# A change to a kernel

A Trainium2 kernel in Tile. Each change is traced through the code before it is run; then its result is given, and at the end why.

## The inputs

From the reference program:

~~~python
kernel_name = 'mk_adaln_ffn_d1_seqx_r4_c4f3bc'
~~~

The reference program's inputs, by name, type and shape:

~~~text
x: float32 [8, 256, 512]
cond_2048: float32 [8, 512]
L0_cond_W_ih: float32 [512, 1536]
L0_cond_W_hh: float32 [512, 1536]
L0_cond_b_ih: float32 [1536]
L0_cond_b_hh: float32 [1536]
L0_ffn_w_gate: float32 [512, 8]
L0_ffn_w_gate_up: float32 [8, 512, 512]
L0_ffn_w_down: float32 [8, 256, 512]
L0_ffn_w_sh_gate_up: float32 [512, 2048]
L0_ffn_w_sh_down: float32 [1024, 512]
~~~

## The kernel

This version passes the check below. Parts that the changes do not touch are left out, as marked.

~~~python
from collections import deque
from contextlib import ExitStack
import concourse.bass as bass
import concourse.tile as tile
from concourse import mybir
from concourse.masks import make_identity, make_upper_triangular
from concourse._compat import with_exitstack
F32 = mybir.dt.float32
BF16 = mybir.dt.bfloat16
I32 = mybir.dt.int32
AF = mybir.ActivationFunctionType
ALU = mybir.AluOpType
AX = mybir.AxisListType
PSUM = bass.MemoryType.PSUM
P = 128
TS = 16
SC = 4
NS = 2
# ... lines 19 to 35 left out
):
    nc = tc.nc
    B, T, D = x.shape
    G3 = w_ih.shape[1]
    E = w_gate.shape[1]
    IM = w_down.shape[1]
    ISH = w_sh_down.shape[0]
    NQ = D // P
    NB = T // TS
    NSH = ISH // IM
    NF = IM // P
    assert B * TS == P and D == 512 and G3 == 3 * D and IM == 256 and ISH % IM == 0
    NTOK = B * T
    NT = (2 * NTOK - E) // P + E
    NM = NTOK // P
    NW = NQ + NF
    assert NT <= P and E * NW == 2 * 2 * 3 * NQ
    const = ctx.enter_context(tc.tile_pool(name="const", bufs=1))
    wts = ctx.enter_context(tc.tile_pool(name="wts", bufs=1))
    xpool = ctx.enter_context(tc.tile_pool(name="xpool", bufs=3))
    state = ctx.enter_context(tc.tile_pool(name="state", bufs=1))
    two = ctx.enter_context(tc.tile_pool(name="two", bufs=2))
    three = ctx.enter_context(tc.tile_pool(name="three", bufs=3))
    dram = ctx.enter_context(tc.tile_pool(name="dram", bufs=1, space=bass.MemoryType.DRAM))
    ps_gru = ctx.enter_context(tc.tile_pool(name="ps_gru", bufs=1, space=PSUM))
    ps_mm = ctx.enter_context(tc.tile_pool(name="ps_mm", bufs=3, space=PSUM))
    ps_o = ctx.enter_context(tc.tile_pool(name="ps_o", bufs=2, space=PSUM))
    ctx.enter_context(tc.manual_schedule())
    x_tiles = {}
    NG = 4
    turns = [(j, c, slice(32 * j + TS * c, 32 * j + TS * (c + 1))) for j in range(4) for c in range(2)]
    def load_x(k):
        xt = xpool.tile([P, NG, P], F32, tag="x", name=f"x_{k}")
        v = x.rearrange("(g c) t (j m) -> j c t g m", c=2, j=4)
        for j, c, ps in turns:
            nc.sync.dma_start(xt[ps], v[j, c, k * TS : (k + 1) * TS])
        x_tiles[k] = xt
    def load_x_plain(k):
        xt = xpool.tile([P, D], F32, tag="x", name=f"x_{k}")
        nc.sync.dma_start(xt, x[:, k * TS : (k + 1) * TS, :])
        x_tiles[k] = xt
    def by_state(w):
        v = w.rearrange("(j q i) n -> j i q n", j=4, i=32)
        return [(slice(32 * j, 32 * j + 32), v[j]) for j in range(4)]
    we = wts.tile([P, E, NW, D], F32, name="we")
    wih = we[:, E - 2 : E].rearrange("p e w n -> p (e w n)").rearrange("p (q n) -> p q n", q=NQ)
    whh = we[:, E - 4 : E - 2].rearrange("p e w n -> p (e w n)").rearrange("p (q n) -> p q n", q=NQ)
    bias = const.tile([P, G3], F32, name="bias")
    bias_h = we[:, 0, 0:2].rearrange("p w n -> p (w n)")
    load_x_plain(0)
    for q in range(NQ):
        if q == NQ - 1:
            nc.sync.dma_start(bias, b_ih.partition_broadcast(P))
            nc.sync.dma_start(bias_h, b_hh[0 : 2 * D].partition_broadcast(P))
# ... lines 90 to 92 left out
    for g in (0, 2, 1):
        cols = slice(g * D, (g + 1) * D)
        nc.sync.dma_start(whh[:, :, cols], w_hh_v[:, :, cols])
    load_x(2)
    h = state.tile([P, NQ, 32], F32, name="h")
    nc.vector.memset(h, 0.0)
    h0v = h0.rearrange("b (q j i) -> b j q i", q=NQ, j=4)
    for j in range(4):
        nc.scalar.dma_start(h[32 * j : 32 * j + B], h0v[:, j])
    nc.scalar.activation(const.tile([P, 1], F32, name="warm"), h[:, 0, B : B + 1], AF.Sigmoid)
    wg = wts.tile([P, NQ, 32], F32, name="wg")
    nc.vector.memset(wg, 0.0)
    wsu = [wts.tile([P, NQ, 2, IM], F32, name=f"wsu_{c}") for c in range(NSH)]
    wsd = [wts.tile([P, NF, D], F32, name=f"wsd_{c}") for c in range(NSH)]
    loads = deque()
    def load(*parts):
        def issue():
            for tile_, src in parts:
                nc.gpsimd.dma_start(tile_, src)
        loads.append(issue)
    def load_shared():
        load((wg[:, :, 0:E], w_gate.rearrange("(q p) e -> p q e", p=P)))
        up = w_sh_gate_up.rearrange("d (two c f) -> two c d f", two=2, f=IM)
        down = w_sh_down.rearrange("(c f p) n -> c p f n", p=P, f=NF)
        for c in range(NSH):
            for two_i in range(2):
                src = up[two_i, c].rearrange("(q p) f -> p q f", p=P)
                for qs in (slice(0, NQ // 2), slice(NQ // 2, NQ)):
                    load((wsu[c][:, qs, two_i, :], src[:, qs]))
            for f in range(NF):
                load((wsd[c][:, f, :], down[c][:, f, :]))
    def load_expert(e):
        for ps, src in by_state(w_gate_up[e]):
            load((we[ps, e, 0:NQ, :], src))
# ... lines 127 to 134 stand in the diff
    make_identity(nc, ident)
    banks = {g: ps_gru.tile([P, D], F32, name=f"ps_{g}") for g in "rnz"}
    for bank in banks.values():
        nc.tensor.matmul(
            bank[:, 0:P], seeds[0][:, 0, 0:P], seeds[0][:, 0, 0:P], start=True, stop=True
        )
    xT_of = {}
    def turn_x_plain(k):
        ps = ps_o.tile([P, NQ, P], F32, tag="po", name=f"xTp_{k}")
        xt = x_tiles.pop(k)
        for q in range(NQ):
            nc.tensor.transpose(ps[:, q, :], xt.rearrange("p (m q) -> p q m", q=NQ)[:, q], ident)
        xT_of[k] = two.tile([P, NG, NQ, 32], F32, tag="xrT", name=f"xT_{k}")
        nc.vector.tensor_copy(
# ... lines 149 to 155 stand in the diff
    ones = const.tile([P, P], BF16, name="ones")
    nc.gpsimd.memset(ones, 1.0)
    before = const.tile([P, E, E], F32, name="before")
    upto = const.tile([P, E, E], F32, name="upto")
    nc.gpsimd.memset(before, 0.0)
    nc.gpsimd.memset(upto, 0.0)
    for e in range(E):
        if e:
            nc.gpsimd.memset(before[:, e, 0:e], 1.0)
        nc.gpsimd.memset(upto[:, e, 0 : e + 1], 1.0)
    def counting(name, n, base, step, channel):
        i = const.tile([P, n], I32, name=f"{name}_i")
        nc.gpsimd.iota(i, [[step, n]], base=base, channel_multiplier=channel)
        f = const.tile([P, n], F32, name=name)
        nc.vector.tensor_copy(f, i)
        return f
    part = counting("part", 1, 0, 0, 1)
    first_place = counting("first_place", E, 0, NTOK, 0)
    full = counting("full", NM, 0, P, 0)
    behind = counting("behind", 1, P - 1, 0, -1)
    ahead = counting("ahead", 1, 1 - P, 0, 1)
    row_of = counting("row_of", 1, 0, 0, 1)
    seq_i = const.tile([P, 1], I32, name="seq_i")
    nc.gpsimd.iota(seq_i, [[0, 1]], base=0, channel_multiplier=1)
    nc.vector.tensor_scalar(seq_i, seq_i, TS.bit_length() - 1, None, ALU.arith_shift_right)
    nc.vector.tensor_scalar(seq_i, seq_i, T - TS, None, ALU.mult)
    nc.vector.tensor_tensor(row_of, row_of, seq_i, ALU.add)
    said_0 = const.tile([P, E, 2], F32, name="said_0")
    said = [const.tile([P, 2, 2], F32, name=f"said_{i}") for i in range(1, 3)]
    sel = const.tile([P, E], F32, name="sel")
    nc.vector.tensor_reduce(
        sel, ident.rearrange("p (q x) -> p x q", q=4)[:, 0:E, :], AX.X, ALU.add
    )
    gi = const.tile([P, 4, 3, P], F32, name="gi")
    gi_dram = [
        [
            dram.tile([4, B, TS, P], F32, name=f"gid_n_{i}"),
            dram.tile([4, B, TS, 2 * P], F32, name=f"gid_rz_{i}"),
        ]
        for i in range(NB)
    ]
    b_hn = b_hh[2 * D : G3].rearrange("(q j i) -> j q i", q=NQ, j=4)
    for j in range(4):
        nc.gpsimd.dma_start(
# ... lines 200 to 205 stand in the diff
    lanes = we[:, 1, 1, 0:P].bitcast(I32)
    nc.gpsimd.iota(lanes, [[T, B], [1, TS]], base=0, channel_multiplier=0)
    nc.vector.memset(vacant[:, :, 1], 0.0)
    nc.vector.tensor_copy(vacant[:, :, 0], lanes)
    load((listed[0 : E * NM], vacant), (listed[E * NM : E * NM + 1], vacant[0:1]))
    spare = deque()
    def for_transposes(shape, name):
        spare.rotate(-1)
# ... lines 214 to 219 stand in the diff
            xT.rearrange("p g q s -> p (g q s)"), x_tiles.pop(k).rearrange("p g (i q) -> p g q i", q=NQ)
        )
        xT_of[k] = xT
        if k + 1 < NB:
            load_x(k + 1)
    def multiply(ps, lhs, rhs, start, stop):
        for c in range(4):
            nc.tensor.matmul(
                ps[32 * c : 32 * c + 32],
                lhs(c),
                rhs,
                start=start,
                stop=stop,
                skip_group_check=True,
# ... lines 234 to 256 stand in the diff
                wih[:, q, g * D + cols.start : g * D + cols.stop],
                start=(q == 0 and cols.start == 0),
                stop=(q == NQ - 1 and cols.stop == D),
            )
# ... lines 261 to 266 stand in the diff
                by_group(bias[:, g * D : (g + 1) * D]),
                ALU.add,
            )
            if g > 0:
                to = gi_dram[k][g % 2].rearrange("j b t n -> (b t) j n")
                projected.add((k, "rzn"[g]))
                by = nc.sync if k else nc.scalar
                if g == 1:
                    by.dma_start(to.rearrange("p j (a n) -> p j a n", a=2), gi[:, :, 0:2, :])
                else:
                    by.dma_start(to, gi[:, :, 2, :])
        return [
            matmul_piece(lambda cols, q=q: issue(q, cols), end if q == NQ - 1 else None)
            for q in range(NQ)
        ]
    projected = set()
    def load_seeds(c, of="nz"):
        k, o = divmod(c * SC, TS)
# ... lines 285 to 306 stand in the diff
        return hc_of[k // 2][:, NG * (k % 2) : NG * (k % 2) + NG]
    def step(n):
        k, t = divmod(n, TS)
        c, ts = divmod(n, SC)
        hT, new = states[n % NH], states[(n + 1) % NH][:, :, 0:B]
        for g, bank in banks.items():
            a = "rzn".index(g)
            for q in range(NQ):
                for j in range(4):
                    nc.tensor.matmul(
                        bank[32 * j : 32 * j + B, 0:P].rearrange("b (k i) -> b k i", k=NQ),
                        hT[:, q, 0:B],
                        whh_v[:, q, a, j, :],
                        start=False,
                        stop=(q == NQ - 1),
                        skip_group_check=True,
                    )
# ... lines 324 to 354 stand in the diff
    lg_of, rank_of, any_of, places_of, chosen, weight_of = {}, {}, {}, {}, {}, {}
# ... lines 356 to 362 stand in the diff
            )
        parts = two.tile([P, P], F32, tag="parts", name=f"parts_{k}", bufs=1)
        nc.scalar.copy(parts, ps[:, 0:P])
        lg_of[k] = ps, parts
    def sum_logits(k):
        ps, parts = lg_of[k]
        multiply(ps[:, P : P + E], columns(parts), sel, start=True, stop=True)
        lg = two.tile([P, E], F32, tag="lg", name=f"lg_{k}")
        nc.scalar.copy(lg, ps[:, P : P + E])
        lg_of[k] = lg
    def order_experts(k):
        lg = lg_of[k]
        of_j = lg.unsqueeze(1).broadcast_to([P, E, E])
        of_e = lg.unsqueeze(2).broadcast_to([P, E, E])
        gt = two.tile([P, E, E], F32, tag="gt", name=f"gt_{k}", bufs=1)
        eq = two.tile([P, E, E], F32, tag="eq", name=f"eq_{k}", bufs=1)
        nc.vector.tensor_tensor(gt, of_j, of_e, ALU.is_gt)
        nc.vector.tensor_tensor(eq, of_j, of_e, ALU.is_equal)
        nc.vector.tensor_tensor(eq, eq, before, ALU.mult)
        nc.vector.tensor_tensor(gt, gt, eq, ALU.add)
        rank = two.tile([P, E], F32, tag="rank", name=f"rank_{k}")
        nc.vector.tensor_reduce(rank, gt, AX.X, ALU.add)
        rank_of[k] = rank
    def weigh(k):
        lg, rank = lg_of.pop(k), rank_of.pop(k)
        ch = two.tile([P, 2, E], F32, tag="ch", name=f"ch_{k}")
        for i in range(2):
            nc.vector.tensor_scalar(ch[:, i, :], rank, float(i), None, ALU.is_equal)
        any_ = two.tile([P, E], BF16, tag="any", name=f"any_{k}")
        nc.vector.tensor_tensor(any_, ch[:, 0, :], ch[:, 1, :], ALU.add)
        any_of[k] = any_
        gap8 = two.tile([P, E], F32, tag="gap8", name=f"gap8_{k}")
        nc.vector.tensor_tensor(gap8, ch[:, 0, :], ch[:, 1, :], ALU.subtract)
        nc.vector.tensor_tensor(gap8, gap8, lg, ALU.mult)
        gap = two.tile([P, 1], F32, tag="gap", name=f"gap_{k}")
        nc.vector.tensor_reduce(gap, gap8, AX.X, ALU.add)
        w2 = two.tile([P, 2], F32, tag="w2", name=f"w2_{k}")
        nc.scalar.activation(w2[:, 0:1], gap, AF.Sigmoid)
        nc.scalar.activation(w2[:, 1:2], gap, AF.Sigmoid, scale=-1.0)
        chosen[k] = ch
        weight_of[k] = w2
    def weigh_all(k):
        ch, w2 = chosen.pop(k), weight_of.pop(k)
        comb = said_0[:, :, 1]
        nc.vector.tensor_scalar(comb, ch[:, 0, :], w2[:, 0:1], None, ALU.mult)
        nc.vector.scalar_tensor_tensor(comb, ch[:, 1, :], w2[:, 1:2], comb, ALU.mult, ALU.add)
# ... lines 409 to 420 stand in the diff
            last = two.tile([P, E], F32, tag="last", name="last", bufs=1)
            nc.vector.tensor_scalar(last, any_, ahead, behind, ALU.mult, ALU.add)
            pl = two.tile([P, E], I32, tag="pl_0", name="pl_0", bufs=1)
            nc.vector.tensor_tensor(pl, place, last, ALU.add)
            nc.vector.tensor_copy(count, any_)
        else:
            ch, w2 = chosen.pop(k), weight_of.pop(k)
            nc.vector.tensor_tensor(ch, ch, place.unsqueeze(1).broadcast_to([P, 2, E]), ALU.mult)
            plf = two.tile([P, 2], F32, tag="plf", name=f"plf_{k}")
            nc.vector.tensor_reduce(plf, ch, AX.X, ALU.add)
            pl = two.tile([P, 2], I32, tag="pl", name=f"pl_{k}")
            nc.vector.tensor_copy(pl, plf)
            nc.vector.tensor_scalar(
                said[k % 2][:, :, 0], row_of.broadcast_to([P, 2]), float(k * TS), None, ALU.add
            )
            nc.vector.tensor_copy(said[k % 2][:, :, 1], w2)
            nc.vector.tensor_tensor(count, count, any_, ALU.add)
        places_of[k] = pl
    def enter(k, i):
        pl = places_of[k]
        nc.gpsimd.indirect_dma_start(
            out=listed.rearrange("r p v -> (r p) v"),
            out_offset=bass.IndirectOffsetOnAxis(ap=pl[:, i : i + 1], axis=0),
            in_=(said[k % 2] if k else said_0)[:, i, :],
            in_offset=None,
        )
    def send_rows(k):
        hr = two.tile([P, NG, P], F32, tag="y", name=f"hr_{k}")
        nc.vector.transpose(
            hr.rearrange("p g m -> p (g m)"), hc_of_block(k).rearrange("p g q s -> p (g q s)")
        )
        v = rows.rearrange("(g c) t (j m) -> j c t g m", c=2, j=4)
        for j, c, ps in turns:
            nc.sync.dma_start(v[j, c, k * TS : (k + 1) * TS], hr[ps])
    laid = {}
    def small(shape, tag, dtype=F32):
# ... lines 457 to 463 stand in the diff
            more = small([E, NM], "parts")
            nc.vector.tensor_tensor(
                more,
                cnt.unsqueeze(2).broadcast_to([P, E, NM]),
                full.unsqueeze(1).broadcast_to([P, E, NM]),
                ALU.is_gt,
            )
            nt = small([E], "nte")
            nc.vector.tensor_reduce(nt, more, AX.X, ALU.add)
            ee = small([E, E], "ee")
            nc.vector.tensor_tensor(ee, upto, nt.unsqueeze(1).broadcast_to([P, E, E]), ALU.mult)
            cum = small([E], "cum")
            nc.vector.tensor_reduce(cum, ee, AX.X, ALU.add)
            past = small([E], "past")
            nc.vector.tensor_scalar(past, cum, part, None, ALU.is_le)
            ex = small([1], "ex")
            nc.vector.tensor_reduce(ex, past, AX.X, ALU.add)
            spread = small([NT + 1], "spread", BF16)
            nc.vector.tensor_scalar(spread[:, 0:NT], ident[:, 0:NT], ex, None, ALU.mult)
            nc.vector.tensor_tensor(spread[:, NT:], ident[:, 0:1], cum[:, E - 1 : E], ALU.mult)
            nc.vector.tensor_tensor(past, past, nt, ALU.mult)
            no = small([1], "no")
            nc.vector.tensor_reduce(no, past, AX.X, ALU.add)
            nc.vector.tensor_tensor(no, part, no, ALU.subtract)
            nc.vector.scalar_tensor_tensor(no, ex, float(NM), no, ALU.mult, ALU.add)
            at = small([1], "at", I32)
            nc.vector.tensor_scalar(at, no, float(E * NM), None, ALU.min)
            got = small([P, 2], "nT")
            nc.gpsimd.indirect_dma_start(
                out=got.rearrange("i p v -> i (p v)"),
                out_offset=None,
                in_=listed.rearrange("r p v -> r (p v)"),
                in_offset=bass.IndirectOffsetOnAxis(ap=at, axis=0),
# ... lines 497 to 503 stand in the diff
            nc.vector.tensor_copy(steer[:, NT:], ps[:, NT:])
            laid["steer"] = steer
        else:
            ps = for_transposes([2, P], "listp")
            for v in range(2):
                nc.tensor.transpose(ps[:, v, :], laid["got"][:, :, v], ident)
            row = small([NT], "row", I32)
            nc.vector.tensor_copy(row, ps[:, 0, 0:NT])
            share = small([NT], "share")
            nc.vector.tensor_copy(share, ps[:, 1, 0:NT])
            laid.update(row=row, share=share)
# ... lines 515 to 526 stand in the diff
        def up_end():
            box["act"] = three.tile([P, IM], F32, tag="act", name=f"act_{name}")
            gated(box["ps"], box["act"])
        def turn():
            ps = for_transposes([NF, P], f"actTp_{name}")
            for f in range(NF):
                nc.tensor.transpose(ps[:, f, :], box["act"][:, f * P : (f + 1) * P], ident)
            actT = two.tile([P, NF, P], F32, tag="again", name=f"actT_{name}")
            nc.scalar.copy(actT, ps)
            box["actT"] = actT
        def down(f):
            done(f, box["actT"][:, f, :], w_down_(f))
        return (
            [before_],
            [lambda q=q: up(q) for q in range(NQ)],
# ... lines 542 to 548 stand in the diff
    def shared_unit(m, u, n):
        c, f = divmod(u, NF)
# ... lines 551 to 557 stand in the diff
                    nc.tensor.matmul(
                        box["ps"][32 * g : 32 * g + 32, two_i, :],
                        wsu[c][:, q, two_i, fs],
                        hc_of[m][:, :, q, :],
                        start=(two_i == 0 and q == 0),
                        stop=(q == NQ - 1),
# ... lines 564 to 582 stand in the diff
                columns(box["act"][:, b * P : (b + 1) * P]),
                wsd[c][:, f, cols],
                start=(u == 0 and cols.start == 0),
# ... lines 586 to 594 stand in the diff
        )
    xr_of = {}
    def fetch_rows(i):
        if i < NT:
            xr_of[i] = xpool.tile([P, D], F32, tag="x", name=f"xr_{i}")
            nc.gpsimd.indirect_dma_start(
                out=xr_of[i],
                out_offset=None,
                in_=rows.rearrange("b t d -> (b t) d"),
                in_offset=bass.IndirectOffsetOnAxis(ap=laid["row"][:, i : i + 1], axis=0),
            )
    def tile_unit(i):
        box = {}
        def before_():
            ps = for_transposes([NQ, P], f"xrTp_{i}")
            xr = xr_of.pop(i)
            for q in range(NQ):
                nc.tensor.transpose(ps[:, q, :], xr[:, q * P : (q + 1) * P], ident)
            xrT = two.tile([P, NQ, P], F32, tag="xrT", name=f"xrT_{i}")
            nc.scalar.copy(xrT, ps)
            box["xrT"] = xrT
            if i + 2 not in (always, always + 1):
                fetch_rows(i + 2)
        def weights(w):
            if "e" not in box:
                box["e"] = nc.values_load(
                    laid["steer"][0:1, i : i + 1],
                    engines=(mybir.EngineType.PE,),
                    min_val=0,
                    max_val=E - 1,
                )
# ... lines 626 to 632 stand in the diff
                nc.vector.tensor_scalar(
                    y, box["y"], laid["share"][:, i : i + 1], None, ALU.mult
                )
                nc.gpsimd.indirect_dma_start(
                    out=out.rearrange("b t d -> (b t) d"),
                    out_offset=bass.IndirectOffsetOnAxis(
                        ap=laid["row"][:, i : i + 1], axis=0
                    ),
                    in_=y,
                    in_offset=None,
                    compute_op=ALU.add,
                )
        return unit(
            f"t{i}",
            box,
            lambda q: box["xrT"][:, q, :],
            lambda q: weights(q),
            lambda f: weights(NQ + f),
            done,
            before_,
        )
    queue = deque()
    under_way = {"up": None, "turn": None}
    down_later = deque()
    def feed_shared(m, u):
        up, down = shared_unit(m, u, NSH * NF)
        queue.extend(up)
        down_later.append(down)
        if len(down_later) > 2:
            queue.extend(down_later.popleft())
    def run_tile(stages):
        last, oldest = under_way["up"], under_way["turn"]
        ups = last[1] if last else []
        for work in [
            *(stages[0] if stages else []),
            *ups[: NQ // 2],
            *(oldest[2] if oldest else []),
            *ups[NQ // 2 :],
            *(oldest[3] if oldest else []),
        ]:
            work()
        under_way.update(up=stages, turn=last)
    nc.vector.transpose(states[0].rearrange("p q b -> p (q b)"), h.rearrange("p q i -> p (q i)"))
    nc.vector.tensor_tensor(bias[:, 0 : 2 * D], bias[:, 0 : 2 * D], bias_h, ALU.add)
# ... lines 677 to 683 stand in the diff
    projections = deque()
    for k in range(1, NB):
# ... lines 686 to 764 stand in the diff
        (22 * MM, lambda k: fetch_rows(0)), (22 * MM, lambda k: fetch_rows(1)),
    ]
    for u in range(NSH * NF):
        feed_shared(k // 2, u)
    while down_later:
        queue.extend(down_later.popleft())
    spent = 0.0
    while queue or routing:
# ... lines 773 to 781 stand in the diff
    tiles = nc.values_load(laid["steer"][0:1, NT : NT + 1], min_val=1, max_val=NT)
    def run_tiles(first, last):
        for i in range(first, last):
            run_tile(tile_unit(i))
        for _ in range(2):
            run_tile(None)
        assert not any(under_way.values())
    always = NTOK * 2 // P + 3
    run_tiles(0, always)
    with tc.If(tiles > always):
        fetch_rows(always)
        fetch_rows(always + 1)
        run_tiles(always, NT)
_INS = [
    "x", "cond_2048", "L0_cond_W_ih", "L0_cond_W_hh", "L0_cond_b_ih", "L0_cond_b_hh",
    "L0_ffn_w_gate", "L0_ffn_w_gate_up", "L0_ffn_w_down", "L0_ffn_w_sh_gate_up", "L0_ffn_w_sh_down",
]
_OUTS = [((8, 256, 512), "float32")]
def kernel(**inputs):
    import numpy as _np
    import concourse.bacc as _bacc
    import concourse.tile as _tile
    from concourse import mybir as _mybir
    from concourse.bass_utils import run_bass_kernel_spmd as _run
    nc = _bacc.Bacc("TRN2", target_bir_lowering=False, num_devices=1)
    arrays, args = {}, []
    for name in _INS:
        a = _np.ascontiguousarray(inputs[name])
        arrays[f"in_{name}_dram"] = a
        args.append(nc.dram_tensor(f"in_{name}_dram", a.shape, _mybir.dt.from_np(a.dtype), kind="ExternalInput").ap())
    for i, (shape, dtype) in enumerate(_OUTS):
        dt = _mybir.dt.from_np(_np.dtype(dtype))
        args.append(nc.dram_tensor(f"out_{i}_dram", shape, dt, kind="ExternalOutput").ap())
# ... lines 815 to 818 left out
~~~

## The check

Each version is built for the chip and then run in the instruction-level simulator with its race detector on. The run must end, and the outputs must be finite and agree with the reference within bounds. A version can fail by a data race, a semaphore race, a deadlock, NaN or inf, wrong values, a read of memory that it has not written, or a refusal by the build. The simulator fills memory that was never written with NaN and refuses most reads of bytes that still belong to an earlier tile. Tile gives a tile its slot at its first write; tiles of one tag take their slots in the order in which the code first writes them, while other ready work may be reordered; a deadlock over slots is found when the kernel is built.

## Change 1, to the kernel above

~~~diff
--- before.py
+++ after.py
@@ -127,8 +127,8 @@
         for f in range(NF):
             load((we[:, e, NQ + f, :], w_down[e, f * P : (f + 1) * P, :]))
     seeds = [const.tile([P, SC, 2 * P], F32, name=f"seeds_{i}") for i in range(NS)]
-    seeds_n = const.tile([P, SC, P], F32, name="seeds_n")
-    seed_hn = const.tile([P, P], F32, name="seed_hn")
+    seeds_n = [const.tile([P, SC, P], F32, name=f"seeds_n_{i}") for i in range(NS)]
+    seed_hn = we[:, 0, 2, 0:P]
     states = [const.tile([P, NQ, 32], F32, name=f"hT_{i}") for i in range(NH)]
     nc.vector.memset(seeds[0], 0.0)
     ident = const.tile([P, P], F32, name="ident")
@@ -149,7 +149,7 @@
             xT_of[k].rearrange("p g q s -> p q g s"), ps.rearrange("p q (g s) -> p q g s", g=NG)
         )
     turn_x_plain(0)
-    for st in [seed_hn, *seeds[1:], seeds_n, *states]:
+    for st in [seed_hn, *seeds[1:], *states]:
         nc.vector.memset(st, 0.0)
     tri = const.tile([P, P], BF16, name="tri")
     make_upper_triangular(nc, tri, val=1.0, diag=False)
@@ -200,6 +200,8 @@
             seed_hn[32 * j : 32 * j + B].rearrange("b (q i) -> b q i", q=NQ),
             b_hn[j].partition_broadcast(B),
         )
+    for tile_ in seeds_n:
+        nc.gpsimd.tensor_copy(tile_, seed_hn.unsqueeze(1).broadcast_to([P, SC, P]))
     rows = dram.tile([B, T, D], F32, name="rows")
     listed = dram.tile([E * NM + 1, P, 2], F32, name="listed")
     vacant = we[:, 1, 0].rearrange("p (l v) -> p l v", v=2)[:, 0:P]
@@ -214,6 +216,7 @@
         n = shape[0] * (shape[1] if len(shape) > 1 else 1)
         bank = spare[0][:, 0:n]
         return bank if len(shape) == 1 else bank.rearrange("p (a b) -> p a b", b=shape[1])
+    turned_x = {}
     def transpose_x(k):
         xT = two.tile([P, NG, NQ, 32], F32, tag="xrT", name=f"xT_{k}")
         nc.vector.transpose(
@@ -234,23 +237,54 @@
             )
     def columns(t_):
         return lambda c: t_[:, 32 * c : 32 * c + 32]
-    MM, TR = 0.86, 0.12
-    HALVES = (slice(0, D // 2), slice(D // 2, D))
+    WINDOW = 1.1
+    afterwards = deque()
+    class Piece:
+        def __init__(self, issue, end=None, parts=NQ, cost=1, size=P):
+            self.issue, self.end, self.parts, self.cost, self.size = issue, end, parts, cost, size
+            self.done = 0
+        def left(self):
+            return (self.parts - self.done) * self.cost
+        def run(self, room):
+            a, b = self.done, self.parts
+            if room is not None:
+                b = min(b, a + int(room / self.cost + 0.5))
+            if b > a or self.parts == 0:
+                self.issue(slice(a * self.size, b * self.size))
+            self.done = b
+            if b == self.parts and self.end is not None:
+                self.end()
+            return (b - a) * self.cost
     def matmul_piece(issue, end=None):
-        def part(cols, last):
-            issue(cols)
-            if last and end is not None:
-                end()
-        return (
-            MM,
-            lambda: part(slice(0, D), True),
-            [(MM / 2, lambda i=i: part(HALVES[i], i == 1)) for i in range(2)],
-        )
+        return Piece(issue, end)
+    def afterward(cost, work):
+        item = [cost, work]
+        afterwards.append(item)
+        def needed():
+            while item in afterwards:
+                afterwards.popleft()[1]()
+        return needed
+    held = deque(maxlen=3)
+    def bank_of(shape, name):
+        if len(held) == 3:
+            for needed in held[0]:
+                needed()
+        readers = []
+        held.append(readers)
+        return ps_mm.tile(shape, F32, tag="mm", name=name), readers
+    def catch_up(room):
+        while afterwards and (room is None or afterwards[0][0] <= room):
+            cost, work = afterwards.popleft()
+            work()
+            if room is not None:
+                room -= cost
     def project(k, g):
         box = {}
         def issue(q, cols):
             if q == 0 and cols.start == 0:
-                box["ps"] = ps_mm.tile([P, D], F32, tag="mm", name=f"gip_{k}_{g}")
+                if k in turned_x:
+                    turned_x.pop(k)()
+                box["ps"], box["readers"] = bank_of([P, D], f"gip_{k}_{g}")
             multiply(
                 box["ps"][:, cols],
                 lambda c: xT_of[k][:, c, q, :],
@@ -261,6 +295,8 @@
         def by_group(t_):
             return t_.rearrange("p (q j i) -> p j q i", q=NQ, j=4)
         def end():
+            box["readers"].append(afterward(0.66, add_bias))
+        def add_bias():
             nc.vector.tensor_tensor(
                 gi[:, :, g, :].rearrange("p j (q i) -> p j q i", q=NQ),
                 by_group(box["ps"]),
@@ -285,22 +321,22 @@
         steps = slice(o, o + SC)
         for g in of:
             assert (k, g) in projected
-            tile_, src = (seeds_n, gi_dram[k][0]) if g == "n" else (seeds[c % NS], gi_dram[k][1])
+            tile_, at_row, src = (
+                (seeds_n[c % NS], B, gi_dram[k][0]) if g == "n" else (seeds[c % NS], 0, gi_dram[k][1])
+            )
             for j in range(4):
                 by = nc.sync if c else nc.scalar
-                by.dma_start(tile_[32 * j : 32 * j + B], src[j, :, steps, :])
-    def turn_seeds(c):
-        nT_of[c] = two.tile([P, SC, NQ, 32], F32, tag="nT", name=f"nT_{c}", bufs=1)
-        nc.vector.transpose(
-            nT_of[c].rearrange("p t q b -> p (t q b)"), seeds_n.rearrange("p t a -> p (t a)")
-        )
-    nT_of = {}
+                row = 32 * j + at_row
+                by.dma_start(tile_[row : row + B], src[j, :, steps, :])
     def open_gate(n, g):
         if n >= T:
             return
         c, t = divmod(n, SC)
-        src = {"r": seeds[c % NS][:, t, 0:P], "z": seeds[c % NS][:, t, P : 2 * P], "n": seed_hn}
-        nc.scalar.copy(banks[g][:, 0:P], src[g])
+        if g == "n":
+            src = seeds_n[c % NS][:, t]
+        else:
+            src = seeds[c % NS][:, t].rearrange("p (a n) -> p a n", a=2)[:, "rz".index(g)]
+        nc.scalar.copy(banks[g][:, 0:P], src)
     whh_v = whh.rearrange("p q (a k j i) -> p q a j k i", a=3, k=NQ, j=4)
     hc_of = {}
     def hc_of_block(k):
@@ -324,31 +360,26 @@
         def turned(g):
             gT = state.tile([P, NQ, 32], F32, tag=f"{g}T", name=f"{g}T_{n}")
             nc.vector.transpose(gT.rearrange("p a b -> p (a b)"), banks[g][:, 0:P])
-            return gT[:, :, 0:B]
-        def made(name):
-            return state.tile([P, NQ, B], F32, tag=name, name=f"{name}_{n}")
-        gr = turned("r")
-        r = made("r")
-        nc.scalar.activation(r, gr, AF.Sigmoid)
+            return gT
+        r = turned("r")[:, :, 0:B]
+        nc.scalar.activation(r, r, AF.Sigmoid)
         open_gate(n + 1, "r")
-        gn = turned("n")
-        nt = made("nt")
-        nc.vector.tensor_tensor(nt, gn, r, ALU.mult)
+        nT = turned("n")
+        nc.vector.tensor_tensor(r, nT[:, :, 0:B], r, ALU.mult)
         open_gate(n + 1, "n")
-        nc.vector.tensor_tensor(nt, nT_of[c][:, ts, :, 0:B], nt, ALU.add)
-        nn = made("nn")
-        nc.scalar.activation(nn, nt, AF.Tanh)
-        gz = turned("z")
-        z = made("z")
-        nc.scalar.activation(z, gz, AF.Sigmoid)
+        nc.vector.tensor_tensor(r, nT[:, :, B : 2 * B], r, ALU.add)
+        nn = r
+        nc.scalar.activation(nn, nn, AF.Tanh)
+        z = turned("z")[:, :, 0:B]
+        nc.scalar.activation(z, z, AF.Sigmoid)
         open_gate(n + 1, "z")
-        hn = made("hn")
+        hn = state.tile([P, NQ, B], F32, tag="hn", name=f"hn_{n}")
         nc.vector.tensor_tensor(hn, hT[:, :, 0:B], nn, ALU.subtract)
         nc.vector.tensor_tensor(hn, z, hn, ALU.mult)
         nc.vector.tensor_tensor(new, nn, hn, ALU.add)
         if t == 0 and k % 2 == 0:
             hc_of[k // 2] = two.tile([P, 2 * NG, NQ, 32], F32, tag="hc", name=f"hc_{k // 2}")
-        nc.gpsimd.tensor_copy(
+        nc.scalar.copy(
             hc_of_block(k).rearrange("p g q (c t) -> p q g c t", t=TS)[:, :, :, :, t],
             new.rearrange("p q (g c) -> p q g c", c=2),
         )
@@ -356,7 +387,7 @@
     count = const.tile([P, E], BF16, name="count")
     def choose(k):
         hc = hc_of_block(k)
-        ps = ps_mm.tile([P, P + E], F32, tag="mm", name=f"lgp_{k}")
+        ps = bank_of([P, P + E], f"lgp_{k}")[0]
         for q in range(NQ):
             nc.tensor.matmul(
                 ps[32 * q : 32 * q + 32, 0:P], wg[:, q, :], hc[:, :, q, :], start=True, stop=True
@@ -409,12 +440,15 @@
         nc.vector.tensor_scalar(
             said_0[:, :, 0], row_of.broadcast_to([P, E]), 0.0, None, ALU.add
         )
-    def give_places(k):
-        any_ = any_of.pop(k)
-        ps = ps_mm.tile([P, E], F32, tag="mm", name=f"posp_{k}")
+    def count_places(k):
+        any_ = any_of[k]
+        ps = bank_of([P, E], f"posp_{k}")[0]
         multiply(ps, columns(tri), any_, start=True, stop=(k == 0))
         if k:
             multiply(ps, columns(ones), count, start=False, stop=True)
+        places_of[k] = ps
+    def give_places(k):
+        any_, ps = any_of.pop(k), places_of.pop(k)
         place = two.tile([P, E], F32, tag="place", name=f"place_{k}")
         nc.vector.tensor_tensor(place, ps, first_place, ALU.add)
         if k == 0:
@@ -457,7 +491,7 @@
         return two.tile([P, *shape], dtype, tag=tag, name=tag, bufs=1)
     def lay_tiles(part_no):
         if part_no == 0:
-            ps = ps_mm.tile([P, E], F32, tag="mm", name="cntp")
+            ps = bank_of([P, E], "cntp")[0]
             nc.tensor.matmul(ps, ones, count, start=True, stop=True)
             cnt = small([E], "cnt")
             nc.vector.tensor_copy(cnt, ps)
@@ -497,7 +531,7 @@
             )
             laid.update(spread=spread, got=got)
         elif part_no == 1:
-            ps = ps_mm.tile([P, NT + 1], F32, tag="mm", name="exp")
+            ps = bank_of([P, NT + 1], "exp")[0]
             nc.tensor.matmul(ps, ones, laid["spread"], start=True, stop=True)
             steer = small([NT + 1], "steer", I32)
             nc.vector.tensor_scalar(steer[:, 0:NT], ps[:, 0:NT], float(E - 1), None, ALU.min)
@@ -515,12 +549,14 @@
     po_of = {}
     def gated(ps, act):
         nc.scalar.activation(act, ps[:, 0:IM], AF.Sigmoid)
+        weighted(ps, act)
+    def weighted(ps, act):
         nc.vector.tensor_tensor(act, ps[:, 0:IM], act, ALU.mult)
         nc.vector.tensor_tensor(act, ps[:, IM : 2 * IM], act, ALU.mult)
     def unit(name, box, lhs, w_up, w_down_, done, before_):
         def up(q):
             if q == 0:
-                box["ps"] = ps_mm.tile([P, 2 * IM], F32, tag="mm", name=f"gu_{name}")
+                box["ps"] = bank_of([P, 2 * IM], f"gu_{name}")[0]
             nc.tensor.matmul(box["ps"], lhs(q), w_up(q), start=(q == 0), stop=(q == NQ - 1))
             if q == NQ - 1:
                 up_end()
@@ -542,7 +578,7 @@
             [turn],
             [lambda f=f: down(f) for f in range(NF)],
         )
-    again = {}
+    again, summed = {}, {}
     def load_again(k):
         again[k] = two.tile([P, D], F32, tag="again", name=f"again_{k}")
         nc.sync.dma_start(again[k], x[:, k * TS : (k + 1) * TS, :])
@@ -551,7 +587,7 @@
         box = {}
         def up(two_i, qs):
             if two_i == 0 and qs[0] == 0:
-                box["ps"] = ps_mm.tile([P, 2, 2 * P], F32, tag="mm", name=f"gu_s{u}_{m}")
+                box["ps"], box["readers"] = bank_of([P, 2, 2 * P], f"gu_s{u}_{m}")
             for q in qs:
                 for g in range(4):
                     fs = slice(f * P + 32 * g, f * P + 32 * g + 32)
@@ -564,19 +600,20 @@
                         skip_group_check=True,
                     )
             if two_i == 1 and qs[-1] == NQ - 1:
-                box["act"] = three.tile([P, 2 * P], F32, tag="act", name=f"act_s{u}_{m}")
-                gated(box["ps"].rearrange("p two t -> p (two t)"), box["act"])
+                act = three.tile([P, 2 * P], F32, tag="act", name=f"act_s{u}_{m}")
+                ps = box["ps"].rearrange("p two t -> p (two t)")
+                nc.scalar.activation(act, ps[:, 0:IM], AF.Sigmoid)
+                box["act"] = act
+                box["gated"] = afterward(0.9, lambda: weighted(ps, act))
+                box["readers"].append(box["gated"])
         def up_piece(two_i):
-            half = NQ // 2
-            parts = (range(half), range(half, NQ))
-            return (
-                MM,
-                lambda: up(two_i, range(NQ)),
-                [(MM / 2, lambda qs=qs: up(two_i, qs)) for qs in parts],
-            )
+            return Piece(lambda qs: up(two_i, range(qs.start, qs.stop)), cost=2, size=1)
         def down(b, cols):
             k = 2 * m + b
+            box["gated"]()
             if u == 0 and cols.start == 0:
+                if k - 2 in summed:
+                    summed.pop(k - 2)()
                 po_of[k] = ps_o.tile([P, D], F32, tag="po", name=f"po_{k}")
             multiply(
                 po_of[k][:, cols],
@@ -586,9 +623,11 @@
                 stop=(u == n - 1 and cols.stop == D),
             )
             if u == n - 1 and cols.stop == D:
-                xt = again.pop(k)
-                nc.vector.tensor_tensor(xt, po_of.pop(k), xt, ALU.add)
-                nc.sync.dma_start(out[:, k * TS : (k + 1) * TS, :], xt)
+                summed[k] = afterward(0.66, lambda: add_up(k))
+        def add_up(k):
+            xt = again.pop(k)
+            nc.vector.tensor_tensor(xt, po_of.pop(k), xt, ALU.add)
+            nc.sync.dma_start(out[:, k * TS : (k + 1) * TS, :], xt)
         return (
             [up_piece(two_i) for two_i in range(2)],
             [matmul_piece(lambda cols, b=b: down(b, cols)) for b in range(2)],
@@ -626,7 +665,7 @@
             return we[:, bass.ds(box["e"], 1), w, :].rearrange("p o n -> p (o n)")
         def done(f, lhs, rhs):
             if f == 0:
-                box["y"] = ps_mm.tile([P, D], F32, tag="mm", name=f"yp_{i}")
+                box["y"] = bank_of([P, D], f"yp_{i}")[0]
             nc.tensor.matmul(box["y"], lhs, rhs, start=(f == 0), stop=(f == NF - 1))
             if f == NF - 1:
                 y = two.tile([P, D], F32, tag="y", name=f"y_{i}")
@@ -677,7 +716,8 @@
     first = [project(0, g) for g in range(3)]
     for q in range(NQ):
         for g in range(3):
-            first[g][q][1]()
+            first[g][q].run(None)
+    catch_up(None)
     load_seeds(0, "z")
     load_seeds(0, "n")
     load_shared()
@@ -686,79 +726,83 @@
         for g in range(3):
             projections.extend(project(k, g))
             if g == 1 and k + 1 < NB:
-                projections.append((0, lambda k=k: transpose_x(k + 1)))
+                projections.append(
+                    Piece(lambda _: None, lambda k=k: turn_x_afterwards(k + 1), parts=0)
+                )
+    def turn_x_afterwards(k):
+        turned_x[k] = afterward(0.75, lambda: transpose_x(k))
     turn_x_plain(1)
     for _ in range(NQ + NQ // 2):
-        projections.popleft()[1]()
-    turn_seeds(0)
+        projections.popleft().run(None)
+    catch_up(None)
     load_seeds(1)
     for g in banks:
         open_gate(0, g)
     for k in range(NB):
         at = {}
-        def when(t, cost, work):
-            at.setdefault(t, []).append((cost, work))
+        def when(t, cost, busy, work):
+            at.setdefault(t, []).append((cost, busy, work))
         if k > 0:
             steps_ = (
-                (choose, 0.25), (sum_logits, 0.25), (order_experts, 0), (weigh, 0),
-                (give_places, 0.25), (send_rows, 0),
-            )
-            for t, (f, cost) in enumerate(steps_):
-                when(t, cost, lambda f=f, k=k: f(k - 1))
+                (choose, 1, 0), (sum_logits, 0.5, 0), (order_experts, 0, 1.2), (weigh, 0, 1.0),
+                (count_places, 0.5, 0), (give_places, 0, 1.2), (send_rows, 0, 0.75),
+            )
+            for t, (f, cost, busy) in enumerate(steps_):
+                when(t, cost, busy, lambda f=f, k=k: f(k - 1))
             if k == 1:
-                when(4, 0, lambda k=k: weigh_all(k - 1))
+                when(4, 0, 0.7, lambda k=k: weigh_all(k - 1))
             for i in range(2 if k > 1 else E):
-                when(5 + i if k > 1 else 5 + 4 * i // 3, 0, lambda k=k, i=i: enter(k - 1, i))
+                when(6 + i if k > 1 else 5 + 4 * i // 3, 0, 0, lambda k=k, i=i: enter(k - 1, i))
         if k > 1 and k % 2:
             for b in (3, 2):
-                when(6, 0, lambda k=k, b=b: load_again(k - b))
+                when(6, 0, 0, lambda k=k, b=b: load_again(k - b))
         if k == 2:
             for e in range(E - 4):
                 load_expert(e)
         if k == NB - 1:
             for e in (E - 2, E - 1):
                 load_expert(e)
-        quota = 33 * MM if k < 2 else sum(p[0] for p in projections) / max(1, NB - 1 - k)
+        quota = 33 * NQ if k < 2 else sum(p.left() for p in projections) / max(1, NB - 1 - k)
         while projections and quota > 0:
-            quota -= projections[0][0]
+            quota -= projections[0].left()
             queue.append(projections.popleft())
         assert k == NB - 1 or len(projections) <= 13 * (NB - 2 - k), "the next block's are made"
         if k > 1:
             half = NSH * NF // 2
             for u in range(half):
                 feed_shared(k // 2 - 1, half * (k % 2) + u)
-        over = 0.0
+        all_of_it = sum(p.left() for p in queue)
+        all_of_it += sum(cost for pieces in at.values() for cost, _, _ in pieces)
+        spent = 0.0
         for t in range(TS):
             n = k * TS + t
             step(n)
-            if (n + 1) % SC == 0 and n + 1 < T:
-                turn_seeds((n + 1) // SC)
-                if (n + 1) // SC + NS - 1 < T // SC:
-                    load_seeds((n + 1) // SC + NS - 1)
-            for _, work in at.get(t, ()):
+            if (n + 1) % SC == 0 and n + 1 < T and (n + 1) // SC + NS - 1 < T // SC:
+                load_seeds((n + 1) // SC + NS - 1)
+            room = WINDOW
+            for cost, busy, work in at.get(t, ()):
                 work()
+                spent += cost
+                room -= busy
+            catch_up(room)
             if loads and (k < 2 or k == NB - 1 or t % 2):
                 loads.popleft()()
-            later_on = sum(cost for s, pieces in at.items() if s >= t for cost, _ in pieces)
-            room = (sum(p[0] for p in queue) + later_on) / (TS - t) - over
-            room -= sum(cost for cost, _ in at.get(t, ()))
-            while queue and (room > 0.25 * MM or queue[0][0] == 0):
-                if len(queue[0]) > 2 and room < 0.75 * MM:
-                    queue.extendleft(reversed(queue.popleft()[2]))
-                piece = queue.popleft()
-                piece[1]()
-                room -= piece[0]
-            over = -room if t < TS - 1 else 0.0
-        while queue:
-            queue.popleft()[1]()
+            due = all_of_it * (t + 1) / TS
+            while queue and (queue[0].left() == 0 or due - spent >= 0.5 * queue[0].cost):
+                spent += queue[0].run(due - spent)
+                if queue[0].left() == 0:
+                    queue.popleft()
+        assert not queue
+    catch_up(None)
     spare.extend(banks.values())
     k = NB - 1
     assert not loads
     for e in (E - 4, E - 3):
         load_expert(e)
+    MM = NQ
     routing = [
-        (0, choose), (MM, sum_logits), (2 * MM, order_experts), (2 * MM, weigh), (5 * MM, give_places),
-        (5 * MM, lambda k: enter(k, 0)), (5 * MM, lambda k: enter(k, 1)), (6 * MM, send_rows),
+        (0, choose), (MM, sum_logits), (2 * MM, order_experts), (2 * MM, weigh),
+        (5 * MM, count_places), (5 * MM, give_places), (5 * MM, lambda k: enter(k, 0)), (5 * MM, lambda k: enter(k, 1)), (6 * MM, send_rows),
         (7 * MM, lambda k: lay_tiles(0)), (8 * MM, lambda k: load_again(k - 1)),
         (8 * MM, load_again), (14 * MM, lambda k: lay_tiles(1)),
         (22 * MM, lambda k: lay_tiles(2)),
@@ -773,9 +817,9 @@
         while routing and (spent >= routing[0][0] or not queue):
             routing.pop(0)[1](k)
         if queue:
-            piece = queue.popleft()
-            piece[1]()
-            spent += piece[0]
+            queue.popleft().run(None)
+            spent += MM
+            catch_up(None)
         if loads:
             loads.popleft()()
     assert not loads
~~~

### Trace

1. The hunks in order.
- `seeds_n` becomes two const tiles, and `seed_hn` becomes the slice `we[:, 0, 2, 0:P]`.
- The memset list loses `seeds_n`.
- A gpsimd copy fills both `seeds_n` tiles from `seed_hn`.
- `turned_x`, `Piece`, `afterwards` and `held`/`bank_of` (tag "mm", 3 slots) appear.
- `project` defers its bias add.
- `load_seeds` writes the n part to rows 32j+8..32j+15; `turn_seeds`/`nT_of` go away.
- `open_gate` takes the n seed from `seeds_n`.
- `step` works in place in `rT` and `zT`, and the hc copy moves to scalar.
- `choose`, `count_places`, `lay_tiles` and the units use `bank_of`.
- `weighted` and `add_up` are deferred.
- The block loop is re-paced, `x` transposes are deferred, and the tail runs `catch_up(None)` after each piece.

2. Sizes: B=8, T=256, NB=16, NQ=4, NF=2, NW=6, so E=48/6=8. `whh` occupies experts 4-5 and `wih` 6-7. `bias_h` is expert 0, w 0-1; `vacant` and `lanes` are expert 1. Does the new `seed_hn` (expert 0, w 2) overlap any of these? No. Expert 0 is overwritten by `load_expert(0)` only at k=2, after the gpsimd copies that alone read the slice; Tile orders that overwrite.

3. Who writes `seeds_n` before its first read? `nc.vector.memset(st, 0.0)` zeroes all 128 rows of `seed_hn`, four gpsimd DMAs put b_hn in rows 32j..32j+7, and `nc.gpsimd.tensor_copy(tile_, seed_hn.unsqueeze(1)...)` covers the whole of both tiles. It is SBUF to SBUF, so legal on GpSimd. `load_seeds(0, "n")` later fills rows 32j+8..15, shape [8, 4, 128] on both sides. Rows 16..31 of each quadrant stay zero, so no NaN enters.

4. Bank n: `nc.scalar.copy(banks[g][:, 0:P], src)` writes all rows; the matmuls write only rows 32j..32j+7 with start=False. The opening `start=True` matmuls set the written-bits on columns 0:P of all quadrants, and the Trainium skill's PSUM page says ScalarE writes leave the bits alone, so the products add to b_hn. Rows 8..15 keep gi_n. The 32x32 transpose gives `nT[32j+i, q, r] = bank[32j+r, 32q+i]`. `nT[:, :, 0:B]` is h·W+b_hn, and `nT[:, :, B:2*B]` is gi_n, the same layout that the removed `nT_of` had. The formula (n·r)+gi_n holds.

5. Seed slots: after step 4c'-1 the code loads c'+1 into slot (c'+1)%2, that of c'-1. The last read of c'-1 was `open_gate(4c'-1)`, issued in step 4c'-2. At n=11 this loads c=4 into slot 0, while step 11 has already opened from c=3 (slot 1). Clean.

6. In-place gates: `r` is read by the n product, then becomes nn, then is read by `hn` and `new`. `rT` has one slot; its next write in step n+1 follows all those reads in program order. The scalar hc copy has q, g, c as free dims (4, 4, 2) on both sides.

7. `Piece`. Block 0 has 33 pieces of 4, so all_of_it=132, 8.25 per step. t=0: due 8.25, so two pieces run, and the remaining 0.25 is below 0.5. A middle block k=4: 9 projections (36), ups 64, downs 32, routing 2, total 134, due 8.375(t+1). At t=15 due equals all_of_it exactly in binary fractions, so the rest runs and `assert not queue` holds.

8. Can a zero-part piece break? With room ≤ -1.5, `int(room / self.cost + 0.5)` would be negative, `b` would differ from `parts`, and `end` would be skipped. Such a piece follows cost-1 pieces, which overshoot by at most 0.5, giving int(0.0)=0. At a step's start room has grown by over 3, against routing costs of at most 1. The case is unreachable.

9. Column parts: `start=(q == 0 and cols.start == 0)` clears the bank's bits in each quadrant; later column parts of q=0 find clear bits and overwrite. Quarters work as halves did. For `up`, size=1 makes qs a range of q, and the first part always starts at 0.

10. "mm" slots: every "mm" tile now goes through `bank_of`, and `held[0]` is the tile opened three allocations before the new one. Its deferred reader is issued first. Is a bank ever reused before its `end` ran? `choose` to `sum_logits` and `count_places` to `give_places` are one step apart, while a queued bank opens about every 16 cost units (two to three steps). Three allocations do not fit between the two calls of either pair.

11. Other slots.
- "po": u==0 forces `summed.pop(k - 2)`.
- "act": `box["gated"]()` runs in each down, and down(u-3) precedes up(u).
- "xrT": the transpose of k+1 reuses the slot of k-1, whose projections are issued, and `turned_x.pop(k)()` forces it before project(k).

12. "again", two slots: `load_again` at t=6 of an odd block needs the earlier `add_up`s issued. In even block 4, up(u1) ends at queue position 76, reached at t=9, where the first of the two downs behind it ends too; t=10's `catch_up` runs that 0.9 item, then the second down ends, leaving two 0.66 items. Block 4 issues one at t=11 and one at t=12 (busy 0 there), ahead of block 5's t=6. In the tail, load_again(14) is due at spent 32, after eight pieces: up 2, down(6,6) 2, up 2, down(6,7) 2; `catch_up(None)` follows the eighth. It closes exactly.

13. `assert (k, g) in projected` now depends on deferred adds. Block 1 is needed at t=11 of block 0; it is projected by about t=2 and drained within three banks. Later, block 13 starts with 171 of 180 pieces made, and block 14 needs 168. Block 15's last are made in block 13. The assertions hold.

14. Routing: `count_places` reads `count` before `give_places` updates it; `places_of[k]` holds ps, is popped, then becomes pl. For k=1, `enter(0,0)` at t=5 is listed after `give_places(0)`, and the last is 5+28//3=14, under 16. For k>1 it moves to t=6, 7. `weigh_all` at t=4 fills `said_0` first.

15. Deferred bias adds stay FIFO, so the g=1 DMA of `gi[:, :, 0:2, :]` follows g=0's add. `MM = NQ` is bound before its only uses. SBUF does not grow: +1.5 KiB for seeds less 1 KiB of `nT` (`got` keeps the other 1 KiB) and 0.5 KiB of small tiles.

16. Weighing: no certain fault was found. The riskiest access is the `again` slot reuse against deferred `add_up`, closed by `catch_up(room)` at t=11 and t=12 of block 4 and by `catch_up(None)` in the tail; next is the "mm" reuse, guarded by `for needed in held[0]`. The forecast is that the version passes.

Verdict before the run: it passes the check (chance of passing: 85 in 100).

### Result

The version passed the check.

## Why change 1 passed

A near version deadlocked:

~~~text
DeadlockException: Deadlock detected!
Tile again_14_23248 (needed by I-23249, InstDMACopy from kernel.py::584) is waiting for a slot of tag 'again' of pool 'two' (bufs=2); all of that tag's slots are held by again_12_22331, again_13_22333.
If the tiles on a line above must be live at the same time, raise bufs= for their tag or give some of them another tag.
  line 858, in kernel: with _tile.TileContext(nc) as tc:
~~~

From that version to this one:

~~~diff
--- before.py
+++ after.py
@@ -818,5 +818,6 @@
             routing.pop(0)[1](k)
         if queue:
-            spent += queue.popleft().run(None)
+            queue.popleft().run(None)
+            spent += MM
             catch_up(None)
         if loads:
~~~

The easiest place to break is the tail, where `load_again` must not come before the `add_up` calls that free the two slots of `again`. `queue` is empty there (`assert not queue`), and `down_later` holds the last two downs of m=6. `feed_shared` therefore queues two ups, two downs, two ups, two downs. Pieces seven and eight finish the sums of blocks 12 and 13.

`routing` asks for `load_again(k - 1)` at `8 * MM`, which is 32. With `spent += MM` each piece counts 4, so 32 is reached after the eighth piece. By then `catch_up(None)` has issued `add_up(12)` and `add_up(13)`.

The near version had `spent += queue.popleft().run(None)`. `run` returns parts times cost: 8 for an up piece, 4 for a down piece. The sum is 8+8+4+4+8 = 32 after five pieces, so `again_14` was asked for before either `add_up` was in the program. The message says just that: `again_14_23248` waits while `again_12_22331` and `again_13_22333` hold both slots.

The rule that `bufs=2` allows two live tiles of the tag comes from the message and the stated check; that a third must here follow a release in the code's order comes from `tc.manual_schedule()`, under which each engine issues its instructions in the order written. The build found the deadlock, so nothing reached a chip.

The trace in hindsight. The forecast was right. Step 12 decided it: "`catch_up(None)` follows the eighth" piece, with load_again(14) due at 32. The near run confirms that this margin is real.

Step 13 is false twice. "block 13 starts with 171 of 180 pieces made": 6+33+33, then 9 in each of blocks 2 to 5 and 8 in each of blocks 6 to 12, give 164. "Block 15's last are made in block 13": block 13 brings the count to 172, and block 14 makes the last 8. The assertions still hold, since projections stand first in the queue.

Steps 7 and 12 take `NSH * NF` as 8, which the printed shapes fix; the tail order of eight pieces does not depend on it. The pass settles the slot doubts, at the build.

To carry over. When a change defers the last reader of a pooled tile and also alters the units of the counter that paces new loads, add up that counter piece by piece and check that each load into a reused slot is still issued after the deferred reader that frees it.
